# A change to a kernel

A Trainium2 kernel in raw Bass. Each change is traced through the code before it is run; then its result is given, and at the end why.

## The inputs

From the reference program:

~~~python
kernel_name = 'mk_conv_preact_d1_conv_nchw128_r2_94fca1'
~~~

The reference program's inputs, by name, type and shape:

~~~text
x: float32 [4, 64, 128, 128]
L0_conv_w_qkv: float32 [192, 64]
L0_conv_b_qkv: float32 [192]
L0_conv_w_dw: float32 [192, 1, 3, 3]
L0_conv_b_dw: float32 [192]
L0_conv_temperature: float32 [4, 1, 1]
L0_conv_w_mlp: float32 [64, 64]
L0_conv_b_mlp: float32 [64]
L0_conv_w_proj: float32 [64, 64]
L0_conv_b_proj: float32 [64]
~~~

## The kernel

This version passes the check below.

~~~python
from contextlib import ExitStack
import numpy as np
import concourse.bass as bass
from concourse import mybir
ALU = mybir.AluOpType
ACT = mybir.ActivationFunctionType
F32 = mybir.dt.float32
AX_X = mybir.AxisListType.X
B, C, H, W = 4, 64, 128, 128
HEADS, WS = 4, 8
HW = WS * WS
QKV = 3 * C
P = 2 * C
PAIRS = B // 2
TAPS = 9
EPS = 1e-5
BAND = 2 * WS
BANDS = H // BAND
CHUNKS = PAIRS * BANDS
COLS = W // WS
HALF = C // 2
NW = 4 * COLS
BATCH = 4
BATCHES = COLS // BATCH
STEPS = CHUNKS * BATCHES
PATCH = WS + 2
NPATCH = PATCH * PATCH
EDGES = 9
K = NPATCH + EDGES
FIXED = 3
WIDE = 2 * BATCH
STAT_ROWS = 512 // W
STATS = H // STAT_ROWS
SPLIT = 16
GATES = 3
LOOKS = (2, 2, 1, 1)
EDGE_CHUNKS = (1, BANDS - 1, BANDS, BANDS + 1, CHUNKS - 1)
NEG = -3.0e38
TAP_ROWS = 32
PX = 2
TILES = P // TAP_ROWS
BUILDS = HW // (PX * TILES)
def units():
    order = [("mean", 0), ("var", 0)]
    order += [("dw", 0, v) for v in range(3 * HALF // SPLIT)]
    for i in range(STEPS):
        order += fillers(i)
    return {name: at for at, name in enumerate(order)}
def fillers(i):
    n, a = i // BATCHES + 1, i % BATCHES
    if n == CHUNKS:
        return []
    if a < 2:
        fill = [("mix", n, g) for g in range(8 * a, 8 * a + 8)]
    else:
        fill = [("dw", n, v) for v in range(3 * (a - 2), 3 * (a - 2) + 3)]
    if (n, a) == (BANDS - 1, 0):
        fill += [("mean", 1)]
    if (n, a) == (BANDS - 1, 1):
        fill += [("var", 1)]
    return fill
def gates_in(i):
    return (0, 1) if i == 0 else (i + 1, i + 2) if i % 2 and i + 2 < STEPS else ()
def gelus_in(i):
    a = i % BATCHES
    return (0, 1) if i == 0 else (i, i + 1) if a == 2 else gates_in(i) if a == 3 else ()
def looks_until(i):
    return min(i // BATCHES * sum(LOOKS) + sum(LOOKS[:i % BATCHES]), STATS)
def build(nc, x, taps, hot, edges, weights, out):
    with ExitStack() as ctx:
        def sb(name, shape, dt=F32):
            return ctx.enter_context(nc.sbuf_tensor(name, shape, dt))
        def psum(name, shape):
            return ctx.enter_context(nc.psum_tensor(name, shape, F32))
        def sem(name):
            return ctx.enter_context(nc.semaphore(name))
        z = sb("z", [P, QKV, NW])
        dw = sb("dw", [P, QKV, HW])
        qkv = sb("qkv", [P, 2, 3, NW, HALF])
        staged = sb("staged", [P, 2, BAND, W])
        T = sb("T", [P, BAND + 2, W + 2])
        patches = sb("patches", [P, 2, COLS, NPATCH])
        seen = sb("seen", [P, 2, STAT_ROWS, W])
        scores = sb("scores", [P, WIDE, C])
        probs_t = sb("probs_t", [P, WIDE, C])
        v_t = sb("v_t", [P, BATCH * P])
        gate = sb("gate", [P, GATES, 2, BATCH, HW])
        neg_max = sb("neg_max", [P, WIDE])
        total = sb("total", [P, WIDE])
        inv_total = sb("inv_total", [P, WIDE])
        stats = sb("stats", [P, STATS, 6])
        mean_var = sb("mean_var", [P, 2])
        small = sb("small", [P, 8])
        zeros = sb("zeros", [P, 2 * (BAND + 2)])
        norm = sb("norm", [P, PAIRS, 2])
        sizes = (P, P, HW, 2 * P, QKV, C, HW, 1)
        consts = sb("consts", [P, sum(sizes)])
        at = [sum(sizes[:n]) for n in range(len(sizes) + 1)]
        ident, group_mean, mlp, proj, w1, other_head, b_mlp, b_proj = (
            consts[:, at[n]:at[n + 1]] for n in range(len(sizes)))
        tap_w = sb("tap_w", [P, 3, QKV])
        hot_b = patches[:].rearrange("p b w k -> p (b w k)")[:, 0:BUILDS * PX * K].rearrange("p (x k) -> p x k", k=K)
        loaded = qkv[:].rearrange("p a k w c -> p (a k w c)").rearrange("p (r w) -> p r w", w=W)
        first = [loaded[:, n * BAND:(n + 1) * BAND] for n in range(6)] + [staged[:, n] for n in range(2)]
        unit_ps = psum("unit_ps", [P, 4, 512])
        rest_ps = psum("rest_ps", [P, 4, 512])
        banks = [unit_ps, rest_ps]
        work = [unit_ps[:, 0:2], unit_ps[:, 2:4]]
        quarter = [half[:, 2 * m:2 * m + 2] for half in banks for m in range(2)]
        pair_ps = rest_ps[:, 0:2]
        turn_ps, proj_ps = pair_ps[:, 0], pair_ps[:, 1]
        score_ps = rest_ps[:, 2:4]
        gate_ps = score_ps[:, :, BATCH * C:]
        x_in = [sem(f"x_in{n}") for n in range(BANDS)]
        consts_in = sem("consts_in")
        taps_in = sem("taps_in")
        hot_in = sem("hot_in")
        edges_in = sem("edges_in")
        t_in = sem("t_in")
        seen_in = [sem("seen_in0"), sem("seen_in1")]
        staged_in = [sem("staged_in0"), sem("staged_in1")]
        stored = [sem("stored0"), sem("stored1")]
        zeroed = sem("zeroed")
        taps_ready = sem("taps_ready")
        full = [sem("full0"), sem("full1")]
        free = [sem("free0"), sem("free1")]
        first_full = [sem(f"first_full{m}") for m in range(4)]
        first_free = [sem(f"first_free{m}") for m in range(4)]
        half_ready = sem("half_ready")
        chain = sem("chain")
        built = sem("built")
        dw_ready = sem("dw_ready")
        first_copied = sem("first_copied")
        aggregated = sem("aggregated")
        centred = sem("centred")
        deviated = sem("deviated")
        seen_done = sem("seen_done")
        patches_ready = sem("patches_ready")
        gate_done = sem("gate_done")
        scores_done = sem("scores_done")
        v_t_done = sem("v_t_done")
        mix_done = sem("mix_done")
        proj_done = sem("proj_done")
        masked = sem("masked")
        max_ready = sem("max_ready")
        shifted = sem("shifted")
        exp_ready = sem("exp_ready")
        total_ready = sem("total_ready")
        inv_ready = sem("inv_ready")
        probs_ready = sem("probs_ready")
        probs_t_ready = sem("probs_t_ready")
        v_t_ready = sem("v_t_ready")
        gate_biased = sem("gate_biased")
        gate_ready = sem("gate_ready")
        table_loaded = sem("table_loaded")
        mixed_ready = sem("mixed_ready")
        out_ready = sem("out_ready")
        number = units()
        halves = x.rearrange("(j b) c h w -> j (b c) h w", j=PAIRS)
        bands = out.rearrange("(j b) c h w -> j (b c) h w", j=PAIRS)
        def wait_full(engine, unit):
            engine.wait_ge(full[number[unit] % 2], number[unit] // 2 + 1)
        def wait_free(engine, unit):
            engine.wait_ge(free[number[unit] % 2], number[unit] // 2 + 1)
        def buffer(unit):
            return number[unit] % 2
        def band_rows(n):
            top = (n % BANDS) * BAND - 1
            return max(top, 0), min(top + BAND + 2, H), max(-top, 0)
        def evacuate_first(engine, copy, g):
            engine.wait_ge(first_full[g % 4], g // 4 + 1)
            copy(z[0:NPATCH, :, 4 * g:4 * g + 4].rearrange("p c (b t) -> p c b t", t=2),
                 quarter[g % 4][0:NPATCH, :, 0:2 * QKV].rearrange("p t (b c) -> p c b t", b=2)
                 ).then_inc(first_free[g % 4], 1)
        def evacuate_mix(engine, copy, n, g):
            unit = ("mix", n, g)
            wait_full(engine, unit)
            copy(z[0:NPATCH, :, 4 * g:4 * g + 4].rearrange("p c (b t) -> p c b t", t=2),
                 work[buffer(unit)][0:NPATCH, :, 0:2 * QKV].rearrange("p t (b c) -> p c b t", b=2)
                 ).then_inc(free[buffer(unit)], 1)
        def evacuate_dw(engine, copy, n, v):
            unit = ("dw", n, v)
            if n > 1:
                engine.wait_ge(v_t_done, (n - 1) * BATCHES)
            wait_full(engine, unit)
            kind, at = kind_of(v)
            copy(qkv[:, n % 2, kind, :, at:at + SPLIT],
                 work[buffer(unit)][:].rearrange("p a (c w) -> p w (a c)", w=NW)
                 ).then_inc(free[buffer(unit)], 1)
        def kind_of(v):
            return (2, 0, 1)[v // (HALF // SPLIT)], v % (HALF // SPLIT) * SPLIT
        block = ctx.enter_context(nc.Block())
        @block.sync
        def _(sp):
            def load_t(n):
                sp.wait_ge(patches_ready, n)
                lo, hi, to = band_rows(n)
                sp.dma_start(T[:, to:to + hi - lo, 1:1 + W], halves[n // BANDS, :, lo:hi, :]).then_inc(t_in, 16)
            def prefill(n):
                if n < 2:
                    sp.wait_ge(seen_done, 2 * BANDS)
                else:
                    sp.wait_ge(stored[n % 2], (n // 2) * 16)
                rows = slice((n % BANDS) * BAND, (n % BANDS + 1) * BAND)
                sp.dma_start(staged[:, n % 2], halves[n // BANDS, :, rows, :]).then_inc(staged_in[n % 2], 16)
            def load_seen(i):
                for p in range(looks_until(i), looks_until(i + 1)):
                    if p >= 2:
                        sp.wait_ge(seen_done, 2 * BANDS + p - 1)
                    rows = slice(p * STAT_ROWS, (p + 1) * STAT_ROWS)
                    sp.dma_start(seen[:, p % 2], halves[1, :, rows, :]).then_inc(seen_in[p % 2], 16)
            def mark_edges(n):
                wait_full(sp, ("dw", n - 1, 5))
                which = 0 if n % BANDS == 0 else 2 if n % BANDS == BANDS - 1 else 1
                sp.dma_start(z[NPATCH + FIXED:K].rearrange("p c w -> p (c w)"),
                             edges[which, FIXED:]).then_inc(edges_in, 16)
            def store(n):
                sp.wait_ge(out_ready, (n + 1) * BATCHES)
                rows = slice((n % BANDS) * BAND, (n % BANDS + 1) * BAND)
                sp.dma_start(bands[n // BANDS, :, rows, :], staged[:, n % 2]).then_inc(stored[n % 2], 16)
            for n in range(BANDS):
                sp.dma_start(first[n], halves[0, :, n * BAND:(n + 1) * BAND, :]).then_inc(x_in[n], 16)
            sp.wait_ge(x_in[BANDS - 1], 16)
            sp.dma_start(z[NPATCH:K].rearrange("p c w -> p (c w)"), edges[0]).then_inc(edges_in, 16)
            prefill(0)
            prefill(1)
            load_t(1)
            load_seen(0)
            for n in range(CHUNKS):
                if n + 1 in EDGE_CHUNKS:
                    mark_edges(n + 1)
                if n + 2 < CHUNKS:
                    load_t(n + 2)
                if n:
                    store(n - 1)
                load_seen(BATCHES * n + 1)
                if n and n + 1 < CHUNKS:
                    prefill(n + 1)
                load_seen(BATCHES * n + 2)
                load_seen(BATCHES * n + 3)
                load_seen(BATCHES * n + 4)
            last = CHUNKS - 1
            for a in range(BATCHES):
                sp.wait_ge(out_ready, last * BATCHES + a + 1)
                columns = slice(a * BATCH * WS, (a + 1) * BATCH * WS)
                sp.dma_start(bands[PAIRS - 1, :, H - BAND:H, columns],
                             staged[:, last % 2, :, columns]).then_inc(stored[last % 2], 16)
            sp.wait_ge(stored[0], 16 * (CHUNKS // 2))
            sp.wait_ge(stored[1], 16 * (CHUNKS // 2 - 1 + BATCHES))
        @block.gpsimd
        def _(pool):
            nc.gpsimd.memset(zeros[:], 0.0).then_inc(zeroed, 1)
        @block.scalar
        def _(act):
            act.dma_start(tap_w[:], taps).then_inc(taps_in, 16)
            act.dma_start(hot_b, hot).then_inc(hot_in, 16)
            act.dma_start(consts[:], weights).then_inc(consts_in, 16)
            def copy(to, of):
                return nc.scalar.activation(to, of, ACT.Copy)
            def evacuate_build(m):
                act.wait_ge(built, m + 1)
                px = PX * TILES
                copy(dw[0:K, :, m * px:(m + 1) * px].rearrange("p c (r x) -> p c r x", x=PX),
                     banks[m % 2][0:K, :, 0:PX * QKV].rearrange("p r (x c) -> p c r x", x=PX)).then_inc(dw_ready, 1)
            def deviation(pair):
                wait_free(act, ("var", pair))
                nc.scalar.activation(small[:, 3:4], small[:, 2:3], ACT.Sqrt).then_inc(deviated, 1)
            def exponent(i):
                act.wait_ge(shifted, i + 1)
                nc.scalar.activation(scores[:], scores[:], ACT.Exp).then_inc(exp_ready, 1)
            def v_up(i):
                act.wait_ge(v_t_done, i + 1)
                if i:
                    act.wait_ge(mix_done, i)
                nc.scalar.activation(v_t[:], turn_ps, ACT.Copy).then_inc(v_t_ready, 1)
            def gelu(j):
                act.wait_ge(gate_biased, j + 1)
                nc.scalar.activation(gate[:, j % GATES], gate[:, j % GATES], ACT.Gelu).then_inc(gate_ready, 1)
            def exp_table(k):
                if k:
                    act.wait_ge(table_loaded, k)
                nc.scalar.activation(small[:, 7:8], zeros[:, 0:1], ACT.Exp).then_inc(table_loaded, 1)
            for m in range(BUILDS):
                evacuate_build(m)
            act.wait_ge(zeroed, 1)
            nc.scalar.activation(small[:, 6:7], zeros[:, 0:1], ACT.Sqrt)
            act.wait_ge(x_in[0], 16)
            act.wait_ge(x_in[1], 16)
            copy(T[:, 1:, 1:1 + W], loaded[:, 0:BAND + 1]).then_inc(first_copied, 1)
            deviation(0)
            for g in range(0, COLS, 2):
                evacuate_first(act, copy, g)
            for v in range(0, 6, 2):
                evacuate_dw(act, copy, 0, v)
            tables = 0
            for i in range(STEPS):
                n, a = i // BATCHES + 1, i % BATCHES
                more = n < CHUNKS
                if a < 2:
                    if more:
                        evacuate_mix(act, copy, n, 8 * a)
                        evacuate_mix(act, copy, n, 8 * a + 1)
                    exponent(i)
                    v_up(i)
                    if more:
                        for g in range(8 * a + 2, 8 * a + 6):
                            evacuate_mix(act, copy, n, g)
                if a == 2:
                    v_up(i)
                    exponent(i)
                    if more:
                        evacuate_dw(act, copy, n, 0)
                if a == 3:
                    exponent(i)
                    if more:
                        evacuate_dw(act, copy, n, 3)
                    v_up(i)
                if (n, a) == (BANDS - 1, 2):
                    deviation(1)
                now = gelus_in(i)
                for j in now:
                    gelu(j)
                    if more and a == 3 and j == now[0]:
                        evacuate_dw(act, copy, n, 4)
                if more and a == 3:
                    evacuate_dw(act, copy, n, 5)
                if now:
                    exp_table(tables)
                    tables += 1
                if more and a == 2:
                    evacuate_dw(act, copy, n, 2)
                if more and a < 2:
                    evacuate_mix(act, copy, n, 8 * a + 6)
                    evacuate_mix(act, copy, n, 8 * a + 7)
        @block.vector
        def _(dve):
            links = [0]
            def copy(to, of):
                return nc.vector.tensor_copy(to, of)
            def link(ins):
                links[0] += 1
                ins.then_inc(chain, 1)
                dve.wait_ge(chain, links[0])
            def aggregate(pair):
                dve.wait_ge(seen_done, 2 * BANDS + pair * STATS)
                nc.vector.bn_aggr(mean_var[:], stats[:].rearrange("p n k -> p (n k)")).then_inc(aggregated, 1)
            def centre(pair):
                unit = ("mean", pair)
                wait_full(dve, unit)
                mean = norm[:, pair, 0:1]
                nc.vector.tensor_copy(mean, work[buffer(unit)][:, 0, 0:1]).then_inc(free[buffer(unit)], 1)
                wait_free(dve, unit)
                link(nc.vector.tensor_tensor(small[:, 0:1], mean_var[:, 0:1], mean, ALU.subtract))
                nc.vector.scalar_tensor_tensor(small[:, 1:2], small[:, 0:1], small[:, 0:1], mean_var[:, 1:2],
                                               op0=ALU.mult, op1=ALU.add).then_inc(centred, 1)
            def variance(pair):
                unit = ("var", pair)
                wait_full(dve, unit)
                nc.vector.tensor_scalar(small[:, 2:3], work[buffer(unit)][:, 0, 0:1], EPS, None,
                                        ALU.add).then_inc(free[buffer(unit)], 1)
            def normaliser(pair):
                dve.wait_ge(deviated, pair + 1)
                link(nc.vector.reciprocal(small[:, 4:5], small[:, 3:4]))
                link(nc.vector.scalar_tensor_tensor(small[:, 5:6], small[:, 4:5], small[:, 4:5], small[:, 2:3],
                                                    op0=ALU.mult, op1=ALU.mult))
                link(nc.vector.tensor_scalar(small[:, 5:6], small[:, 5:6], -0.5, 1.5, ALU.mult, ALU.add))
                link(nc.vector.tensor_tensor(norm[:, pair, 1:2], small[:, 4:5], small[:, 5:6], ALU.mult))
            def pad(edge, pair):
                size = edge.shape[1] * edge.shape[2]
                over = zeros[:, 0:size] if size <= 2 * (BAND + 2) else zeros[:, 0:1].to_broadcast([P, size])
                over = over.rearrange("p (r c) -> p r c", r=edge.shape[1])
                link(nc.vector.tensor_scalar(edge, over, norm[:, pair, 0:1], None, ALU.add))
            def pads(n):
                pair, band = n // BANDS, n % BANDS
                if n:
                    dve.wait_ge(t_in, n * 16)
                else:
                    dve.wait_ge(zeroed, 1)
                    dve.wait_ge(first_copied, 1)
                    dve.wait_ge(built, BUILDS)
                if band == 0:
                    pad(T[:, :, 0:W + 2:W + 1], pair)
                    pad(T[:, 0:1, :], pair)
                if band == BANDS - 1:
                    pad(T[:, BAND + 1:, :], pair)
                if n == 1:
                    dve.wait_ge(first_full[3], COLS // 4)
                if n > 1:
                    wait_full(dve, ("mix", n - 1, COLS - 1))
            def normalise(n, b, at=0, size=COLS):
                pair = n // BANDS
                rows = T[:, b * WS:b * WS + PATCH, at * WS:]
                line = rows.ap[1][0]
                windows = bass.AP(rows.tensor, rows.offset, [rows.ap[0], [WS, size], [line, PATCH], [1, PATCH]])
                last = nc.vector.tensor_scalar(patches[:, b, at:at + size].rearrange("p w (r c) -> p w r c", r=PATCH),
                                               windows, norm[:, pair, 0:1], norm[:, pair, 1:2], ALU.subtract, ALU.mult)
                if b == 1:
                    last.then_inc(patches_ready if at + size == COLS else half_ready, 1)
            def look(p):
                dve.wait_ge(seen_in[p % 2], (p // 2 + 1) * 16)
                nc.vector.bn_stats(stats[:, p], seen[:, p % 2]).then_inc(seen_done, 1)
            def mix(i):
                dve.wait_ge(mix_done, i + 1)
                dve.wait_ge(gate_ready, i + 1)
                held = gate[:, i % GATES].rearrange("p b g y -> p b (g y)")
                nc.vector.tensor_tensor(held, pair_ps[:, :, 0:BATCH * HW], held, ALU.mult).then_inc(mixed_ready, 1)
            def scores_up(i):
                dve.wait_ge(scores_done, i + 1)
                if i:
                    dve.wait_ge(probs_t_ready, i)
                over = [P, 2, BATCH, C]
                nc.vector.tensor_tensor(scores[:].rearrange("p (h g) d -> p h g d", h=2),
                                        score_ps[:, :, 0:BATCH * C].rearrange("p h (g d) -> p h g d", d=C),
                                        other_head.unsqueeze(1).unsqueeze(1).to_broadcast(over),
                                        ALU.add).then_inc(masked, 1)
                dve.wait_ge(masked, i + 1)
                nc.vector.tensor_reduce(neg_max[:], scores[:], AX_X, ALU.max, negate=True).then_inc(max_ready, 1)
                dve.wait_ge(max_ready, i + 1)
                nc.vector.tensor_tensor(scores[:], scores[:], neg_max[:].unsqueeze(2).to_broadcast([P, WIDE, C]),
                                        ALU.add).then_inc(shifted, 1)
            def gate_up(j):
                dve.wait_ge(gate_done, j + 1)
                if j >= GATES:
                    dve.wait_ge(proj_done, j - GATES + 1)
                nc.vector.tensor_tensor(
                    gate[:, j % GATES], gate_ps.rearrange("p b (g y) -> p b g y", y=HW),
                    b_mlp.unsqueeze(1).unsqueeze(1).to_broadcast([P, 2, BATCH, HW]), ALU.add).then_inc(gate_biased, 1)
            def divide(i):
                dve.wait_ge(exp_ready, i + 1)
                nc.vector.tensor_reduce(total[:], scores[:], AX_X, ALU.add).then_inc(total_ready, 1)
                dve.wait_ge(total_ready, i + 1)
                nc.vector.reciprocal(inv_total[:], total[:]).then_inc(inv_ready, 1)
                dve.wait_ge(inv_ready, i + 1)
                nc.vector.tensor_tensor(scores[:], scores[:], inv_total[:].unsqueeze(2).to_broadcast([P, WIDE, C]),
                                        ALU.mult).then_inc(probs_ready, 1)
            def turn(i):
                dve.wait_ge(probs_ready, i + 1)
                if i:
                    dve.wait_ge(mix_done, i)
                nc.vector.transpose(probs_t[:].rearrange("p w d -> p (w d)"),
                                    scores[:].rearrange("p w d -> p (w d)")).then_inc(probs_t_ready, 1)
            def residual(i):
                n, a = i // BATCHES, i % BATCHES
                dve.wait_ge(proj_done, i + 1)
                dve.wait_ge(staged_in[n % 2], (n // 2 + 1) * 16)
                to = staged[:, n % 2, :, a * BATCH * WS:(a + 1) * BATCH * WS]
                nc.vector.scalar_tensor_tensor(to, proj_ps.rearrange("p (r c) -> p r c", r=BAND),
                                               b_proj, to, op0=ALU.add, op1=ALU.add).then_inc(out_ready, 1)
            dve.wait_ge(taps_in, 16)
            wide = tap_w
            nc.vector.tensor_tensor(wide[:, 0], wide[:, 0], wide[:, 1], ALU.mult).then_inc(taps_ready, 1)
            dve.wait_ge(taps_ready, 1)
            nc.vector.tensor_tensor(wide[:, 0], wide[:, 0], wide[:, 2], ALU.mult).then_inc(taps_ready, 1)
            for n in range(BANDS):
                dve.wait_ge(x_in[n], 16)
                for r in range(BAND // STAT_ROWS):
                    last = nc.vector.bn_stats(stats[:, n * (BAND // STAT_ROWS) + r],
                                              first[n][:, r * STAT_ROWS:(r + 1) * STAT_ROWS])
                last.then_inc(seen_done, 2)
            dve.wait_ge(consts_in, 16)
            aggregate(0)
            centre(0)
            pads(0)
            variance(0)
            normaliser(0)
            for at in (0, COLS // 2):
                for b in range(2):
                    normalise(0, b, at, COLS // 2)
            for g in range(1, COLS, 2):
                evacuate_first(dve, copy, g)
            pads(1)
            normalise(1, 0)
            normalise(1, 1)
            for v in range(1, 6, 2):
                evacuate_dw(dve, copy, 0, v)
            for i in range(STEPS):
                n, a = i // BATCHES + 1, i % BATCHES
                if i:
                    mix(i - 1)
                if (n, a) == (BANDS - 1, 1):
                    centre(1)
                if (n, a) == (BANDS - 1, 2):
                    variance(1)
                scores_up(i)
                now = gates_in(i)
                if now:
                    gate_up(now[0])
                elif i:
                    residual(i - 1)
                divide(i)
                turn(i)
                if now:
                    if i:
                        residual(i - 1)
                    gate_up(now[1])
                if n < CHUNKS and a == 2:
                    evacuate_dw(dve, copy, n, 1)
                if (n, a) == (BANDS - 1, 2):
                    normaliser(1)
                if a == 2 and n + 1 < CHUNKS:
                    pads(n + 1)
                    normalise(n + 1, 0)
                if a == 3 and n + 1 < CHUNKS:
                    normalise(n + 1, 1)
                for p in range(looks_until(i), looks_until(i + 1)):
                    look(p)
                if looks_until(i) < STATS <= looks_until(i + 1):
                    aggregate(1)
            mix(STEPS - 1)
            residual(STEPS - 1)
        @block.tensor
        def _(pe):
            def take(unit):
                if number[unit] > 1:
                    pe.wait_ge(free[buffer(unit)], number[unit] // 2)
                return work[buffer(unit)]
            def build_dw(m):
                if m > 1:
                    pe.wait_ge(dw_ready, m - 1)
                for x in range(PX):
                    for r in range(TILES):
                        rows = slice(r * TAP_ROWS, (r + 1) * TAP_ROWS)
                        last = nc.tensor.matmul(banks[m % 2][0:K, r, x * QKV:(x + 1) * QKV],
                                                hot_b[rows, m * PX + x, :], tap_w[rows, 0], start=True, stop=True)
                last.then_inc(built, 1)
            def group_mean_of(pair):
                unit = ("mean", pair)
                to = take(unit)
                pe.wait_ge(aggregated, pair + 1)
                nc.tensor.matmul(to[:, 0, 0:1], group_mean, mean_var[:, 0:1], start=True,
                                 stop=True).then_inc(full[buffer(unit)], 1)
            def group_var_of(pair):
                unit = ("var", pair)
                to = take(unit)
                pe.wait_ge(centred, pair + 1)
                nc.tensor.matmul(to[:, 0, 0:1], group_mean, small[:, 1:2], start=True,
                                 stop=True).then_inc(full[buffer(unit)], 1)
            def mix_channels(n, g):
                unit = ("mix", n, g)
                to = take(unit)
                if g == 0:
                    pe.wait_ge(patches_ready, n + 1)
                mix_group(to, g).then_inc(full[buffer(unit)], 1)
            def mix_group(to, g):
                for b in range(2):
                    for t in range(2):
                        image = slice(t * C, (t + 1) * C)
                        last = nc.tensor.matmul(
                            to[0:NPATCH, t, b * QKV:(b + 1) * QKV],
                            patches[image, b, g], w1[image],
                            start=True, stop=True)
                return last
            def mix_first(g):
                if g >= 4:
                    pe.wait_ge(first_free[g % 4], g // 4)
                if g == 0:
                    pe.wait_ge(half_ready, 1)
                    wait_free(pe, ("mean", 0))
                    wait_free(pe, ("var", 0))
                if g == COLS // 2:
                    pe.wait_ge(patches_ready, 1)
                mix_group(quarter[g % 4], g).then_inc(first_full[g % 4], 1)
            def depthwise(n, v):
                unit = ("dw", n, v)
                to = take(unit)
                if v == 0 and n == 0:
                    for m in range(4):
                        pe.wait_ge(first_free[m], COLS // 4)
                if v == 0 and n:
                    wait_free(pe, ("mix", n, COLS - 2))
                    wait_free(pe, ("mix", n, COLS - 1))
                if v == 0:
                    pe.wait_ge(edges_in, 16 * (1 + sum(n >= m for m in EDGE_CHUNKS)))
                kind, at = kind_of(v)
                for m in range(SPLIT):
                    for h in range(2):
                        c = kind * C + h * HALF + at + m
                        last = nc.tensor.matmul(to[h * HW:(h + 1) * HW, m // 8, m % 8 * NW:(m % 8 + 1) * NW],
                                                dw[0:K, c, :], z[0:K, c, :], start=True, stop=True)
                last.then_inc(full[buffer(unit)], 1)
            def fill(units):
                for unit in units:
                    if unit[0] == "mix":
                        mix_channels(*unit[1:])
                    elif unit[0] == "dw":
                        depthwise(*unit[1:])
                    elif unit[0] == "mean":
                        group_mean_of(unit[1])
                    else:
                        group_var_of(unit[1])
            def qkv_of(n):
                wait_free(pe, ("dw", n, 4))
                wait_free(pe, ("dw", n, 5))
            def windows(i, g):
                at = 4 * (i % BATCHES * BATCH + g)
                return qkv[:, i // BATCHES % 2, :, at:at + 4].rearrange("p k w c -> p k (w c)")
            def side(b, h):
                return slice((h ^ b) * HW, (h ^ b) * HW + HW)
            def score(i):
                if i:
                    pe.wait_ge(masked, i)
                    pe.wait_ge(gate_biased, max(j for m in range(i) for j in gates_in(m)) + 1)
                for g in range(BATCH):
                    q, k = windows(i, g)[:, 0], windows(i, g)[:, 1]
                    for b in range(2):
                        pair = slice(b * C, (b + 1) * C)
                        for h in range(2):
                            rows = slice(h * HW, (h + 1) * HW)
                            last = nc.tensor.matmul(score_ps[pair, h, g * C:(g + 1) * C], q[rows, pair], k[rows, pair],
                                                    start=True, stop=True)
                last.then_inc(scores_done, 1)
            def gates(j, i):
                pe.wait_ge(masked, i + 1)
                if j:
                    pe.wait_ge(gate_biased, j)
                if j // BATCHES > i // BATCHES:
                    wait_free(pe, ("dw", j // BATCHES, 0))
                    wait_free(pe, ("dw", j // BATCHES, 1))
                for g in range(BATCH):
                    for b in range(2):
                        for h in range(2):
                            rows = slice(h * HW, (h + 1) * HW)
                            last = nc.tensor.matmul(gate_ps[side(b, h), b, g * HW:(g + 1) * HW],
                                                    windows(j, g)[rows, 2, b * C:(b + 1) * C], mlp[rows],
                                                    start=True, stop=True)
                last.then_inc(gate_done, 1)
            def turn_v(i):
                if i:
                    pe.wait_ge(mixed_ready, i)
                for g in range(BATCH):
                    last = nc.tensor.transpose(pair_ps[:, 0, g * P:(g + 1) * P], windows(i, g)[:, 2], ident)
                last.then_inc(v_t_done, 1)
            def apply_probs(i):
                pe.wait_ge(v_t_ready, i + 1)
                pe.wait_ge(probs_t_ready, i + 1)
                if i:
                    pe.wait_ge(out_ready, i)
                for g in range(BATCH):
                    for h in range(2):
                        at = slice((2 * g + h) * HW, (2 * g + h + 1) * HW)
                        for b in range(2):
                            rows = slice(b * C, (b + 1) * C)
                            last = nc.tensor.matmul(pair_ps[side(b, h), b, g * HW:(g + 1) * HW],
                                                    probs_t[rows, h * BATCH + g, :], v_t[rows, at],
                                                    start=True, stop=True)
                last.then_inc(mix_done, 1)
            def project(i):
                pe.wait_ge(mixed_ready, i + 1)
                for b in range(2):
                    last = nc.tensor.matmul(proj_ps[:, b * 4 * HW:(b + 1) * 4 * HW], proj[:, b * P:(b + 1) * P],
                                            gate[:, i % GATES, b].rearrange("p g (r c) -> p r g c", c=WS),
                                            start=True, stop=True)
                last.then_inc(proj_done, 1)
            pe.wait_ge(hot_in, 16)
            pe.wait_ge(taps_ready, 2)
            for m in range(BUILDS):
                build_dw(m)
            pe.wait_ge(dw_ready, BUILDS)
            pe.wait_ge(consts_in, 16)
            group_mean_of(0)
            group_var_of(0)
            for g in range(COLS):
                mix_first(g)
            for v in range(6):
                depthwise(0, v)
            for i in range(STEPS):
                units_now = fillers(i)
                now = gates_in(i)
                cut = (2, 4, 6) if i % BATCHES < 2 else (0, 1, 3) if i % BATCHES == 2 else (1, 2, 3)
                if i % BATCHES == 0:
                    qkv_of(i // BATCHES)
                score(i)
                fill(units_now[:cut[0]])
                if now:
                    gates(now[0], i)
                if i:
                    project(i - 1)
                turn_v(i)
                fill(units_now[cut[0]:cut[1]])
                if now:
                    gates(now[1], i)
                fill(units_now[cut[1]:cut[2]])
                apply_probs(i)
                fill(units_now[cut[2]:])
            project(STEPS - 1)
_ORDER = ("x", "taps", "hot", "edges", "weights")
def _hot():
    hot = np.zeros((TAP_ROWS, HW, K), np.float32)
    for y in range(WS):
        for x in range(WS):
            at = hot[:, y * WS + x]
            for tap in range(TAPS):
                dy, dx = divmod(tap, 3)
                at[tap, (y + dy) * PATCH + x + dx] = 1
                left, right = x == 0 and dx == 0, x == WS - 1 and dx == 2
                top, bottom = y == 0 and dy == 0, y == WS - 1 and dy == 2
                at[TAPS + tap, NPATCH:] = (1, -left, -right, -top, -bottom, top and left, top and right,
                                           bottom and left, bottom and right)
            at[2 * TAPS, NPATCH] = 1
    return hot.reshape(TAP_ROWS, BUILDS, TILES, PX, K).transpose(2, 0, 1, 3, 4).reshape(P, BUILDS * PX * K)
def _edges():
    w = np.arange(NW)
    g, b = w // 4, w // 2 % 2
    rows = []
    for at in range(3):
        left, right = g == 0, g == COLS - 1
        top, bottom = (b == 0) & (at == 0), (b == 1) & (at == 2)
        rows.append(np.stack([w >= 0, left, right, top, bottom, top & left, top & right, bottom & left,
                              bottom & right]))
    return np.repeat(np.stack(rows)[:, :, None].astype(np.float32), QKV, 2).reshape(3, EDGES, QKV * NW)
def _other_head():
    head = np.arange(P) % C // (C // HEADS)
    return np.where(head[:, None] == head[None, :C], 0.0, NEG).astype(np.float32)
def kernel(x, L0_conv_w_qkv, L0_conv_b_qkv, L0_conv_w_dw, L0_conv_b_dw, L0_conv_temperature, L0_conv_w_mlp,
           L0_conv_b_mlp, L0_conv_w_proj, L0_conv_b_proj):
    import concourse.bacc as _bacc
    from concourse.bass_utils import run_bass_kernel_spmd as _run
    def everywhere(row):
        return np.broadcast_to(row, (P, row.size))
    w_qkv, w_dw = np.asarray(L0_conv_w_qkv), np.asarray(L0_conv_w_dw).reshape(QKV, TAPS)
    b_qkv, b_dw = np.asarray(L0_conv_b_qkv), np.asarray(L0_conv_b_dw)
    f = w_qkv.dtype
    none = np.zeros((TAP_ROWS - 2 * TAPS - 1, QKV), f)
    ones = np.ones((TAPS, QKV), f)
    per_head = np.repeat(np.asarray(L0_conv_temperature).reshape(HEADS), C // HEADS)
    temper = np.concatenate([per_head, np.ones(2 * C, f)])
    chan = np.arange(P)
    group = (0.5 * (chan[:, None] // 2 == chan[None, :] // 2)).astype(f)
    w_proj = np.asarray(L0_conv_w_proj)
    proj = np.zeros((2, 2, HALF, 2, 2, C), f)
    for b in range(2):
        for h in range(2):
            for t in range(2):
                proj[h ^ b, t, :, b, t] = w_proj[:, h * HALF:(h + 1) * HALF].T
    arrays = {
        "x": np.asarray(x),
        "taps": np.concatenate([np.concatenate([
            np.concatenate([w_dw.T, w_dw.T, b_dw[None], none]),
            np.concatenate([ones, np.broadcast_to(b_qkv, (TAPS, QKV)), ones[:1], none]),
            np.broadcast_to(temper, (TAP_ROWS, QKV))], 1)] * TILES),
        "hot": _hot(),
        "edges": _edges(),
        "weights": np.concatenate([
            np.eye(P, dtype=f), group, np.concatenate([np.asarray(L0_conv_w_mlp).T] * 2),
            proj.reshape(P, 2 * P), np.concatenate([w_qkv.T] * 2), _other_head(),
            everywhere(np.asarray(L0_conv_b_mlp)), np.concatenate([np.asarray(L0_conv_b_proj)] * 2).reshape(P, 1)], 1),
    }
    nc = _bacc.Bacc("TRN2", target_bir_lowering=False, num_devices=1)
    given, args = {}, []
    for name in _ORDER:
        a = np.ascontiguousarray(arrays[name])
        given[f"in_{name}"] = a
        args.append(nc.dram_tensor(f"in_{name}", a.shape, mybir.dt.from_np(a.dtype), kind="ExternalInput").ap())
    args.append(nc.dram_tensor("out_y", (B, C, H, W), F32, kind="ExternalOutput").ap())
    build(nc, *args)
    return _run(nc, [given], core_ids=[0]).results[0]["out_y"]
~~~

## The check

Each version is built for the chip and then run in the instruction-level simulator with its race detector on. The run must end, and the outputs must be finite and agree with the reference within bounds. A version can fail by a data race, a semaphore race, a deadlock, NaN or inf, wrong values, a read of memory that it has not written, or a refusal by the build. The simulator fills memory that was never written with NaN and refuses most reads of bytes that still belong to an earlier tile.

## Change 1, to the kernel above

~~~diff
--- before.py
+++ after.py
@@ -44,8 +44,10 @@
     order = [("mean", 0), ("var", 0)]
     order += [("dw", 0, v) for v in range(3 * HALF // SPLIT)]
     for i in range(STEPS):
-        order += fillers(i)
+        order += [unit for unit in fillers(i) if not aside(unit)]
     return {name: at for at, name in enumerate(order)}
+def aside(unit):
+    return unit[0] == "mix" and unit[2] % 8 == 3
 def fillers(i):
     n, a = i // BATCHES + 1, i % BATCHES
     if n == CHUNKS:
@@ -124,6 +126,8 @@
         taps_ready = sem("taps_ready")
         full = [sem("full0"), sem("full1")]
         free = [sem("free0"), sem("free1")]
+        aside_full = sem("aside_full")
+        aside_free = sem("aside_free")
         first_full = [sem(f"first_full{m}") for m in range(4)]
         first_free = [sem(f"first_free{m}") for m in range(4)]
         half_ready = sem("half_ready")
@@ -178,6 +182,10 @@
             copy(z[0:NPATCH, :, 4 * g:4 * g + 4].rearrange("p c (b t) -> p c b t", t=2),
                  work[buffer(unit)][0:NPATCH, :, 0:2 * QKV].rearrange("p t (b c) -> p c b t", b=2)
                  ).then_inc(free[buffer(unit)], 1)
+        def evacuate_aside(engine, copy, n, g):
+            engine.wait_ge(aside_full, (n - 1) * 2 + g // 8 + 1)
+            copy(z[0:NPATCH, :, 4 * g:4 * g + 4].rearrange("p c (b t) -> p c b t", t=2),
+                 pair_ps[0:NPATCH, :, 0:2 * QKV].rearrange("p t (b c) -> p c b t", b=2)).then_inc(aside_free, 1)
         def evacuate_dw(engine, copy, n, v):
             unit = ("dw", n, v)
             if n > 1:
@@ -303,18 +311,13 @@
                     exponent(i)
                     v_up(i)
                     if more:
-                        for g in range(8 * a + 2, 8 * a + 6):
+                        for g in (8 * a + 2, 8 * a + 4, 8 * a + 5):
                             evacuate_mix(act, copy, n, g)
-                if a == 2:
+                if a >= 2:
                     v_up(i)
                     exponent(i)
                     if more:
-                        evacuate_dw(act, copy, n, 0)
-                if a == 3:
-                    exponent(i)
-                    if more:
-                        evacuate_dw(act, copy, n, 3)
-                    v_up(i)
+                        evacuate_dw(act, copy, n, 3 * a - 6)
                 if (n, a) == (BANDS - 1, 2):
                     deviation(1)
                 now = gelus_in(i)
@@ -406,6 +409,8 @@
                 nc.vector.tensor_tensor(held, pair_ps[:, :, 0:BATCH * HW], held, ALU.mult).then_inc(mixed_ready, 1)
             def scores_up(i):
                 dve.wait_ge(scores_done, i + 1)
+                if i % 2 or i == 0:
+                    dve.wait_ge(gate_done, min(i + 2, STEPS) if i else 1)
                 if i:
                     dve.wait_ge(probs_t_ready, i)
                 over = [P, 2, BATCH, C]
@@ -485,13 +490,17 @@
                 now = gates_in(i)
                 if now:
                     gate_up(now[0])
-                elif i:
+                if a == 2:
+                    gate_up(i + 1)
+                if a < 2 and i:
                     residual(i - 1)
                 divide(i)
                 turn(i)
-                if now:
-                    if i:
-                        residual(i - 1)
+                if a >= 2:
+                    residual(i - 1)
+                if n < CHUNKS and a < 2:
+                    evacuate_aside(dve, copy, n, 8 * a + 3)
+                if now and (a == 3 or i == 0):
                     gate_up(now[1])
                 if n < CHUNKS and a == 2:
                     evacuate_dw(dve, copy, n, 1)
@@ -550,6 +559,11 @@
                             patches[image, b, g], w1[image],
                             start=True, stop=True)
                 return last
+            def mix_aside(i, n, g):
+                pe.wait_ge(v_t_ready, i + 1)
+                if i:
+                    pe.wait_ge(out_ready, i)
+                mix_group(pair_ps, g).then_inc(aside_full, 1)
             def mix_first(g):
                 if g >= 4:
                     pe.wait_ge(first_free[g % 4], g // 4)
@@ -578,9 +592,11 @@
                         last = nc.tensor.matmul(to[h * HW:(h + 1) * HW, m // 8, m % 8 * NW:(m % 8 + 1) * NW],
                                                 dw[0:K, c, :], z[0:K, c, :], start=True, stop=True)
                 last.then_inc(full[buffer(unit)], 1)
-            def fill(units):
+            def fill(i, units):
                 for unit in units:
-                    if unit[0] == "mix":
+                    if aside(unit):
+                        mix_aside(i, *unit[1:])
+                    elif unit[0] == "mix":
                         mix_channels(*unit[1:])
                     elif unit[0] == "dw":
                         depthwise(*unit[1:])
@@ -599,7 +615,7 @@
             def score(i):
                 if i:
                     pe.wait_ge(masked, i)
-                    pe.wait_ge(gate_biased, max(j for m in range(i) for j in gates_in(m)) + 1)
+                    pe.wait_ge(gate_biased, max(j for m in range(i) for j in gates_in(m)) + 1 - (i % BATCHES == 2))
                 for g in range(BATCH):
                     q, k = windows(i, g)[:, 0], windows(i, g)[:, 1]
                     for b in range(2):
@@ -610,7 +626,8 @@
                                                     start=True, stop=True)
                 last.then_inc(scores_done, 1)
             def gates(j, i):
-                pe.wait_ge(masked, i + 1)
+                if j == gates_in(i)[1]:
+                    pe.wait_ge(masked, i + 1)
                 if j:
                     pe.wait_ge(gate_biased, j)
                 if j // BATCHES > i // BATCHES:
@@ -635,6 +652,8 @@
                 pe.wait_ge(probs_t_ready, i + 1)
                 if i:
                     pe.wait_ge(out_ready, i)
+                if i % BATCHES < 2 and i // BATCHES + 1 < CHUNKS:
+                    pe.wait_ge(aside_free, i // BATCHES * 2 + i % BATCHES + 1)
                 for g in range(BATCH):
                     for h in range(2):
                         at = slice((2 * g + h) * HW, (2 * g + h + 1) * HW)
@@ -665,23 +684,24 @@
                 depthwise(0, v)
             for i in range(STEPS):
                 units_now = fillers(i)
-                now = gates_in(i)
-                cut = (2, 4, 6) if i % BATCHES < 2 else (0, 1, 3) if i % BATCHES == 2 else (1, 2, 3)
-                if i % BATCHES == 0:
+                a, now = i % BATCHES, gates_in(i)
+                cut = (2, 6) if a < 2 else (0, 3) if a == 2 else (0, 2)
+                if a == 0:
                     qkv_of(i // BATCHES)
                 score(i)
-                fill(units_now[:cut[0]])
                 if now:
                     gates(now[0], i)
+                fill(i, units_now[:cut[0]])
                 if i:
                     project(i - 1)
                 turn_v(i)
-                fill(units_now[cut[0]:cut[1]])
-                if now:
+                fill(i, units_now[cut[0]:cut[1]])
+                if now and (a == 3 or i == 0):
                     gates(now[1], i)
-                fill(units_now[cut[1]:cut[2]])
+                fill(i, units_now[cut[1]:])
+                if now and a == 1:
+                    gates(now[1], i)
                 apply_probs(i)
-                fill(units_now[cut[2]:])
             project(STEPS - 1)
 _ORDER = ("x", "taps", "hot", "edges", "weights")
 def _hot():
~~~

### Trace

1. Hunks in order.
- `units()` drops units for which `aside(unit)` holds (mix g=3 and g=11), so `number` and the buffer parity change.
- Semaphores `aside_full` and `aside_free` are added.
- `evacuate_aside` copies `pair_ps[0:100, :, 0:384]` to `z`.
- ScalarE: g=3 and g=11 leave its loop; at a=3, `v_up` now precedes `exponent`.
- VectorE: `scores_up` gains a `gate_done` wait; `gate_up` and `residual` move; the aside copy is added.
- TensorE: `mix_aside` writes `pair_ps`; the `gate_biased` bound of `score` falls by 1 at a=2; the first gate loses its `masked` wait; `apply_probs` gains an `aside_free` wait; the step order changes.

2. Numbering. `order` starts with mean, var and six dw units (0–7). Chunk 1 then has mix 0,1,2,4,5,6,7 as 8–14, 8,9,10,12..15 as 15–21, and dw as 22–27. `fill` issues in that same order. Does any consumer still look up an aside name in `number`? `pads` uses mix 15, `depthwise` mixes 14 and 15, and ScalarE g in (2,4,5), (10,12,13), 0,1,6,7 and so on. None is 3 or 11, so there is no KeyError.

3. Aside counts. At i=0, `mix_aside(0,1,3)` raises `aside_full` to 1; VectorE waits for (1-1)*2+0+1=1; `apply_probs(0)` waits for `aside_free` 1. At i=1, g=11, the values are 2, 2 and 2. At i=57 (n=15, a=1) they are 28+1+1=30 and 14*2+1+1=30. In the last chunk `fillers` is empty, VectorE's `n < CHUNKS` is false and `i // BATCHES + 1 < CHUNKS` is false, so the counts match.

4. Is `pair_ps` free when the aside writes it? `turn_ps` is read by `v_up(i)`; `v_t_ready >= i + 1` covers it. Bank 1 is read by `residual(i-1)`; `out_ready >= i` covers it. `mix(i-1)` was already covered by `project`'s wait on `mixed_ready`. The next TensorE writer of those banks is `apply_probs(i)`, held by `aside_free`. In between, TensorE writes only `unit_ps` and `score_ps`. This suspicion is closed for every a<2 step.

5. Does `z` stay ordered now that VectorE writes columns of it? Depthwise of chunk n starts at a=2, after TensorE passed `aside_free` twice in `apply_probs`. The old contents of `z` were last read by the previous dw units, earlier on TensorE than the aside, and the Trainium skill's page on TensorE says matmuls complete in program order. `patches` is overwritten only after `wait_full(dve, ("mix", n - 1, COLS - 1))`, and mix 15 follows aside 11. The copy is legal: VectorE may read PSUM, and `evacuate_first(dve, ...)` has the same four-dimensional form.

6. Gate order. VectorE trips: i=0 `gate_up` 0 and 1; i=1 gives 2; i=2 gives 3; i=3 gives 4 and 5; i=5 gives 6; i=6 gives 7; i=61 gives 62; i=62 gives 63. TensorE makes gates 0,1 | 2,3 | 4,5 | … | 62,63 in the same order. ScalarE takes 0,1 at i=0, 2,3 at i=2 and 4,5 at i=3, each after its bias add in the schedule.

7. Gate columns share the banks of `score_ps`. Can VectorE read scores while `gates(now[0])` writes? `scores_up(1)` waits for `gate_done` 3, which is gate 2; `scores_up(3)` for 5; `scores_up(63)` for min(65,64)=64. Even steps after 0 make no gates. Gate 3 at i=1 waits `masked >= 2` and `gate_biased >= 3`, so VectorE's reads of scores and of gate 2 are over. `score(2)` waits only for `gate_biased` 3, leaving gate 3 unread: it writes columns 0–255 while gate 3 sits at 256–511, and `start=True` clears bits, not data, per the skill's PSUM page. `gate_up(3)` follows `scores_up(2)`, hence `score(2)` is done. `score(3)` needs 4, so `gate_up(3)` precedes it.

8. Row tiles: `score` writes bank h from row half h; `gates` writes bank b from row half h. With the `masked` wait gone, gate b=0,h=1 (bank 0, partitions 64–127, upper rows) follows score b=1,h=0 (same bank and partitions, lower rows) by three instructions. The skill's PSUM page warns of such pairs when truly simultaneous. Between them sit score b=1,h=1, in the very tile the gate needs, and gate b=0,h=0. Starts and ends are in program order and score b=1,h=0 has only 64 columns like its successor; the gate cannot enter its tile before score b=1,h=1 has streamed. The bytes are disjoint. The printed lines show no explicit wait, so a small risk remains.

9. Deadlock, early steps. At i=0, TensorE runs score, gate 0, mixes 0,1, turn, mix 2, aside, mixes 4,5, gate 1, mixes 6,7. `scores_up(0)` needs gate 0 only. The aside needs `v_up(0)`, which needs `exponent(0)`, which needs `shifted`. Gate 1 needs gate 0 biased. ScalarE's `gelu(1)` precedes its copies of 6,7, and gate 1 precedes those mixes on TensorE. At i=1, gate 2 needs `gate_biased` 2, from VectorE's end of i=0. No cycle.

10. Steps a=2 and a=3. `gates(4,3)` waits for dw(1,0) and dw(1,1), freed by ScalarE and VectorE at i=2, before `scores_up(3)`. `gate_up(3)` wants `proj_done` 1, `gate_up(4)` 2, `gate_up(5)` 3; `project(2)` runs before `turn_v(3)`. dw 4 needs dw 2 freed, at ScalarE's i=2. dw 5 needs dw 3, copied before `gelu(4)`. `residual(1)` after `turn(2)` gives `out_ready` 2 before `apply_probs(2)` demands it. All satisfied.

11. Mean and var now precede `apply_probs`. At i=24 mean needs `aggregated` 2, given at i=20 when `looks_until` goes from 30 to 32, and the buffer of mix 6, which ScalarE frees. Mix 9 at i=25 takes mean's buffer, freed by `centre(1)` after `mix(24)`; `apply_probs(24)` is already issued. Var at i=25 needs `centred` 2 from that same `centre`, and mix 14's buffer. dw 1 at i=26 waits for `variance(1)`, which comes after `mix(25)`. No cycle.

12. Forecast: no definite fault is found. The riskiest new access is the aside write to `pair_ps`, closed by `v_t_ready`, `out_ready` and the `aside_free` wait in `apply_probs`. The residual doubt is step 8's row-tile adjacency in the score banks, which would be a bank conflict.

Verdict before the run: it passes the check (chance of passing: 80 in 100).

### Result

The version failed with a data race.

~~~text
PsumBankConflict: PSUM bank conflict (core 0): PE WRITE(rest_ps) and the earlier PE WRITE(rest_ps) both use PSUM bank 6, partitions 64-95, and nothing orders them: the earlier instruction is PE instruction #337 and engine PE is only synchronized with PE instructions through #322. PSUM collision: two Tensor Engine matmuls from different row tiles (stationary operands at SBUF partitions 0 and 64, tiling mode 64x64) write the same PSUM bank quadrant (partitions 64-127 and 64-127) without ordering. The PE array runs different row tiles of one tiling mode concurrently; on trn2 this is NRT error 1004 (PSUM_COLLISION) at 4 or more fp32 columns per matmul and silently wrong sums at 1-2 columns.
Prior Instruction I-3802 :  PE Matmult out=[dt.float32@rest_ps_set+132288:[[2048, 64], [1, 64]]] in=[dt.float32@qkv_set+2496:[[12288, 64], [1, 64]], dt.float32@qkv_set+448:[[12288, 64], [1, 64]]] start_tensor_calc=True stop_tensor_calc=True tile_size=(64, 64) tile_position=(0, 64) 
Current Instruction I-3805 :  PE Matmult out=[dt.float32@rest_ps_set+132352:[[2048, 64], [1, 64]]] in=[dt.float32@consts_set+57664:[[897, 64], [1, 64]], dt.float32@qkv_set+790528:[[12288, 64], [1, 64]]] start_tensor_calc=True stop_tensor_calc=True tile_size=(64, 64) tile_position=(64, 64) 
~~~

## Trying a fix

Step 8 found it: I-3802 is `score(0)`, g=3, b=1, h=0; I-3805 is gate 0, g=0, b=0, h=1, in bank 6. First gates need `scores_done`, since `masked` would now deadlock. `score` at a=2 follows the unread second gate likewise and needs `gate_done`.

~~~diff
--- before.py
+++ after.py
@@ -617,4 +617,6 @@
                     pe.wait_ge(masked, i)
                     pe.wait_ge(gate_biased, max(j for m in range(i) for j in gates_in(m)) + 1 - (i % BATCHES == 2))
+                if i % BATCHES == 2:
+                    pe.wait_ge(gate_done, i + 2)
                 for g in range(BATCH):
                     q, k = windows(i, g)[:, 0], windows(i, g)[:, 1]
@@ -629,4 +631,6 @@
                 if j == gates_in(i)[1]:
                     pe.wait_ge(masked, i + 1)
+                else:
+                    pe.wait_ge(scores_done, i + 1)
                 if j:
                     pe.wait_ge(gate_biased, j)
~~~

Each added wait names a completion from TensorE's own earlier work, so neither can close a cycle. `scores_done` reaches i+1 at the end of `score(i)`; `gate_done` reaches 4 before `score(2)` and 64 before `score(62)`. The two directions between `score` and `gates` are then ordered, while `scores_up` keeps its early gate. The remaining risk is another unordered access hidden behind this first message, but the aside's banks are covered by their own waits. Chance of passing: 88 in 100.

The patched version passed the check.

The run confirms that the two waits leave no conflict that the check reports; the patched version was not run on a chip. The patch cures the fault and keeps the early gate before `scores_up`. It gives up the overlap of the tail of `score` with the first gate, even on partitions 0–63, where the row tiles agree. The `gate_done` hunk was not tested alone.

## Why change 1 failed

The rule, stated by the message and by the Trainium skill's PSUM page, is that different row tiles of one tiling mode need synchronisation within one bank quadrant, even on one engine. Before the change, `pe.wait_ge(masked, i + 1)` in every `gates` call and the full `gate_biased` count in `score` supplied it.

The page measured error 1004 for such writes at four or more columns, so the hazard is real on a chip. Whether this pair overlaps there was not run.

The trace in hindsight. Step 8 found the exact pair, then kept it as "a small risk". It assumed that "Starts and ends are in program order" and an intervening matmul in the gate's own tile were enough. That is a timing argument, not synchronisation, and step 8 itself recorded that no explicit wait remained.

Tabulating row half by bank and partition half would have shown the mismatch between `score` and `gates` in both banks on partitions 64–127. Reading the three conditions in `gates` shows that `gates(0, 0)` has no wait left at all.

Step 7 also closed too early. It passed `score(2)` against unread gate 3 because columns differ and `start=True` clears only bits, but the collision rule goes by bank and quadrant. With `- (i % BATCHES == 2)`, `score(2)` waits only for `gate_biased` 3, so its b=1 writes would likely meet the same check against gate 3. No run tested that alone; the patched version orders it with `gate_done`.

To carry over. When a wait between two groups of TensorE matmuls that share PSUM banks is removed, tabulate the row tile of each writer per bank and quadrant. Where row tiles of one tiling mode differ, disjoint columns and queue order do not replace the wait.
